# A change to a kernel

A Trainium2 kernel in raw Bass. Each change is traced through the code before it is run; then its result is given, and at the end why.

## The inputs

From the reference program:

~~~python
kernel_name = 'mk_hybrid_d2_jaxref_r8_969c8b'
~~~

The reference program's inputs, by name, type and shape:

~~~text
L0_attn_a_x: float32 [16, 256, 128]
L0_attn_a_w_aq: float32 [128, 8, 128]
L0_attn_a_w_ak: float32 [128, 8, 128]
L0_attn_a_w_av: float32 [128, 8, 128]
L0_attn_a_w_ao: float32 [8, 128, 128]
L0_attn_b_W_qkv: float32 [128, 3072]
L0_attn_b_b_qkv: float32 [3072]
L0_attn_b_W_out: float32 [1024, 128]
L0_attn_b_b_out: float32 [128]
L0_ffn_ln1_w: float32 [128]
L0_ffn_ln1_b: float32 [128]
L0_ffn_w_qkv: float32 [128, 384]
L0_ffn_w_proj: float32 [128, 128]
L0_ffn_ln2_w: float32 [128]
L0_ffn_ln2_b: float32 [128]
L0_ffn_gate_w: float32 [128, 8]
L0_ffn_gate_b: float32 [8]
L0_ffn_w1: float32 [8, 128, 512]
L0_ffn_w2: float32 [8, 512, 128]
L1_attn_a_Wq: float32 [128, 128]
L1_attn_a_bq: float32 [128]
L1_attn_a_Wk: float32 [128, 128]
L1_attn_a_bk: float32 [128]
L1_attn_a_Wv: float32 [128, 128]
L1_attn_a_bv: float32 [128]
L1_attn_a_Wo: float32 [128, 128]
L1_attn_a_bo: float32 [128]
L1_attn_a_scale: float32 [1]
L1_attn_b_ln1_g: float32 [128]
L1_attn_b_ln1_b: float32 [128]
L1_attn_b_in_proj_w: float32 [128, 512]
L1_attn_b_conv_w: float32 [256, 1, 4]
L1_attn_b_conv_b: float32 [256]
L1_attn_b_x_proj_w: float32 [256, 32]
L1_attn_b_dt_proj_w: float32 [16, 256]
L1_attn_b_dt_proj_b: float32 [256]
L1_attn_b_A_log: float32 [256, 16]
L1_attn_b_D_skip: float32 [256]
L1_attn_b_out_proj_w: float32 [256, 128]
L1_attn_b_ln2_g: float32 [128]
L1_attn_b_ln2_b: float32 [128]
L1_attn_b_q_w: float32 [128, 128]
L1_attn_b_k_w: float32 [128, 32]
L1_attn_b_v_w: float32 [128, 32]
L1_attn_b_o_w: float32 [128, 128]
L1_attn_b_ln3_g: float32 [128]
L1_attn_b_ln3_b: float32 [128]
L1_attn_b_w1: float32 [128, 512]
L1_attn_b_w2: float32 [512, 128]
L1_attn_b_w3: float32 [128, 512]
L1_ffn_Wq: float32 [128, 128]
L1_ffn_bq: float32 [128]
L1_ffn_Wk: float32 [128, 128]
L1_ffn_bk: float32 [128]
L1_ffn_Wv: float32 [128, 128]
L1_ffn_bv: float32 [128]
L1_ffn_Wo: float32 [128, 128]
L1_ffn_bo: float32 [128]
L1_ffn_ln1_g: float32 [128]
L1_ffn_ln1_b: float32 [128]
L1_ffn_ln2_g: float32 [128]
L1_ffn_ln2_b: float32 [128]
L1_ffn_gate_w: float32 [128, 8]
L1_ffn_gate_b: float32 [8]
L1_ffn_W1: float32 [8, 128, 512]
L1_ffn_b1: float32 [8, 512]
L1_ffn_W2: float32 [8, 512, 128]
L1_ffn_b2: float32 [8, 128]
~~~

## The kernel

This version passes the check below. Parts that the changes do not touch are left out, as marked.

~~~python
from contextlib import ExitStack
import concourse.bass as bass
from concourse import mybir
import numpy as np
F32 = mybir.dt.float32
BF16 = mybir.dt.bfloat16
F32R = mybir.dt.float32r
I32 = mybir.dt.int32
U32 = mybir.dt.uint32
ALU = mybir.AluOpType
ACT = mybir.ActivationFunctionType
AX = mybir.AxisListType
P = 128
SEQS, L, D = 16, 256, 128
TILES = SEQS * L // P
QT = L // P
TURNS = SEQS // 2
# ... lines 18 to 22 left out
    def __init__(self, sem, per=1, lead=0):
        self.sem = sem
        self.per, self.lead = per, lead
    def at(self, i, k=1):
        return i * self.per + (k + self.lead)
class Chain:
    def __init__(self, eng, own, i):
        self.eng, self.own, self.i, self.n = eng, own, i, 0
    def step(self, ins):
        ins.then_inc(self.own.sem, 1)
        self.n += 1
    def settle(self):
        self.eng.wait_ge(self.own.sem, self.own.at(self.i, self.n))
# ... lines 36 to 49 left out
    def sig(name, per=1, lead=0):
        sem = nc.alloc_semaphore(prefix + name)
        held.append(sem)
        return Signal(sem, per, lead)
# ... lines 54 to 56 left out
class Norm:
    def __init__(self, sb, sig, name, tiles=GT, per=1):
# ... lines 59 to 65 left out
    def statistics(self, dve, chain, hold, src):
        for t in range(self.tiles):
            chain.step(dve.bn_stats(self.stats[:, t, :], src(t)))
        chain.settle()
        dve.sem_inc(hold, 1)
        for t in range(self.tiles):
            chain.step(dve.bn_aggr(self.mv[:, t, :], self.stats[:, t, :]))
        chain.settle()
        dve.tensor_scalar(self.ve[:], self.mv[:, :, 1], EPS, None, ALU.add).then_inc(self.var_ready.sem, 1)
# ... lines 75 to 79 left out
    def on_vector(self, dve, chain, hold, i, src, dst):
        self.statistics(dve, chain, hold, src)
# ... lines 82 to 87 left out
def await_(eng, signal, count):
    if count > 0:
        eng.wait_ge(signal.sem, count)
def small_attention(nc, core, name, *, src, norms, affine, w, q_scale, bq=None, bk=None, bv=None,
                    rope=None, causal=False, finish, out_norm=None, prefetch=None):
    H, DH = 16, 8
# ... lines 94 to 100 stand in the diff
    with ExitStack() as ctx:
        sb, ps, sig = allocator(nc, ctx, name)
        S = [ps("S0"), ps("S1")]
# ... lines 104 to 106 left out
        if rope:
            plan = {0: "h", 2: "mt1", 3: "qq", 4: "kk", 6: "v", 7: "n0", 8: "n1", 9: "mt0", 11: "on", 13: "out"}
        else:
            plan = {0: "h", 2: "mt1", 3: "qk", 5: "v", 6: "n0", 7: "n1", 9: "mt0", 10: "on", 12: "out"}
# ... lines 111 to 121 stand in the diff
        hn = sb("hn", [P, QT, D]) if norms == 2 else None
        stats = sb("stats", [P, QT, 6])
        mv = sb("mv", [P, QT, 2])
# ... lines 125 to 132 left out
        Q = sb("Q", [P, 2, 2, 4, L], F32R)
        K = sb("K", [P, 2, 2, 2, 4, L], F32R)
        Vp = sb("Vp", [P, 3, QT, H, 32])
        rowmax = sb("rowmax", [P, 2, QT, 8])
        maxparts = sb("maxparts", [P, 2, QT, P], BF16)
# ... lines 138 to 141 left out
        on = sb("on", [P, QT, D])
        onT = sb("onT", [P, L])
        fin = sb("fin", [P, QT, D]) if finish == "y_norm" else None
        ostats = sb("ostats", [P, QT, 6])
# ... lines 146 to 152 stand in the diff
        sent = [sig(f"sent{hp}", SENDS) for hp in range(2)]
        max_copied, max_sent = sig("max_copied", 2), [sig(f"max_sent{hp}", 16) for hp in range(2)]
        scored, maxed = sig("scored", 16), sig("maxed", 16)
        max_parted = sig("max_parted", 2)
        turned, exped = sig("turned", UNITS), sig("exped", UNITS)
        masked = sig("masked", UNITS)
        weighed, oT_copied = sig("weighed", 2), sig("oT_copied", 2)
# ... lines 160 to 164 left out
        def inside(n):
            return 0 <= n < SEQS
# ... lines 167 to 179 left out
            def step(self, ins):
                ins.then_inc(self.ended.sem, 1)
                self.n += 1
            def settle(self):
                self.eng.wait_ge(self.ended.sem, self.n)
        @block.sync
        def _(sp):
            if prefetch:
                prefetch(sp)
            def store(n):
                sp.wait_ge(parted.sem, parted.at(n))
                await_(sp, sent[1], sent[1].at(n, 0))
                for part in range(2):
                    for x in range(2):
                        sp.dma_start(core.bounce[x, :, part].rearrange("r i q -> r (i q)"),
# ... lines 195 to 201 stand in the diff
                sp.wait_ge(stored.sem, stored.at(n, 64))
                for lane in range(2):
                    first = 16 * hp + 8 * lane
                    for m in range(2):
                        rows = slice(32 * lane + 16 * m, 32 * lane + 16 * m + 16)
                        sp.dma_start(Q[rows, n % 2, hp].rearrange("p i q -> p (i q)").bitcast(F32),
                                     core.bounce[0, first:first + 8, m].rearrange("d i q -> d (i q)")[:, None]
                                     .to_broadcast([8, 2, 4 * L])).then_inc(sent[hp].sem, 16)
                        sp.dma_start(K[rows, n % 2, hp, lane].rearrange("p i q -> p (i q)").bitcast(F32),
                                     core.bounce[1, first:first + 8].rearrange("d b i q -> (d b) (i q)"))\
                            .then_inc(sent[hp].sem, 16)
            def send_max(n, hp):
                sp.wait_ge(max_copied.sem, max_copied.at(n, hp + 1))
                sp.dma_start(Q[64:68, n % 2, hp].rearrange("p i q -> p (i q)").bitcast(F32),
                             maxT[:, hp].bitcast(F32)).then_inc(max_sent[hp].sem, 16)
            for r in ROUNDS:
                if inside(r + 1):
                    send(r + 1, 1)
                if inside(r):
                    send_max(r, 1)
                if inside(r + 2):
                    store(r + 2)
                    send(r + 2, 0)
                if inside(r + 1):
                    send_max(r + 1, 0)
# ... lines 227 to 237 stand in the diff
                own.settle()
                await_(pool, f_made, turn_of["h", n - 1] + 1 if n else 0)
                if keeps:
                    first = [core.Y[:, n * QT + t, :] for t in range(QT)]
                else:
                    first = [yn[:, t, :] for t in range(QT)]
                for t in range(QT):
                    ins = pool.tensor_scalar(first[t], SRC[:, n * QT + t, :], mv[:, t, 0:1], rstd[:, t:t + 1],
                                             ALU.subtract, ALU.mult)
                if norms == 2:
                    own.step(ins)
                    own.step(pool.tensor_tensor(out=shift[:], in0=mv[:, :, 1], in1=rstd[:], op=ALU.mult))
                    own.settle()
                    own.step(pool.tensor_tensor(out=shift[:], in0=shift[:], in1=rstd[:], op=ALU.mult))
                    own.settle()
                    own.step(pool.tensor_scalar(shift[:], shift[:], EPS, None, ALU.add))
                    own.settle()
                    own.step(pool.tensor_tensor(out=again[:], in0=shift[:], in1=core.minus_half[:, 0:QT], op=ALU.pow))
                    own.settle()
                    for t in range(QT):
                        ins = pool.tensor_scalar(hn[:, t, :], core.Y[:, n * QT + t, :], again[:, t:t + 1], None,
                                                 ALU.mult)
                ins.then_inc(normed.sem, 1)
            def advance(n):
                if finish == "X_plus":
                    pool.wait_ge(normed.sem, normed.at(n))
                    pool.tensor_tensor(out=stream(core.X, n), in0=stream(core.X, n),
                                       in1=w["bo"][:, None, :].to_broadcast([P, QT, D]), op=ALU.add)\
                        .then_inc(advanced.sem, 1)
                elif finish == "y_norm":
                    await_(pool, f_made, turn_of["h", n] + 1)
                    pool.tensor_tensor(out=stream(core.Y, n), in0=stream(core.Y, n),
                                       in1=out_norm[1][:, None, :].to_broadcast([P, QT, D]), op=ALU.add)\
                        .then_inc(advanced.sem, 1)
            def part(n):
                if rope:
                    for x in range(2):
                        pool.wait_ge(f_taken.sem, turn_of["qk"[x] * 2, n] + 1)
                        own.step(pool.tensor_tensor(out=full[:, x, :], in0=rt[:, x, 0, :], in1=rt[:, x, 1, :],
                                                    op=ALU.add))
                    own.settle()
                    if q_scale != 1.0:
                        own.step(pool.tensor_scalar(full[:, 0, :], full[:, 0, :], q_scale, None, ALU.mult))
                        own.settle()
                else:
                    pool.wait_ge(f_taken.sem, turn_of["qk", n] + 1)
                await_(pool, stored, stored.at(n - 1, 64))
                own.step(pool.tensor_copy(parts[:, 0], full[:]))
                own.settle()
                pool.tensor_tensor(out=parts[:, 1], in0=full[:], in1=parts[:, 0], op=ALU.subtract)\
# ... lines 288 to 295 stand in the diff
                    one = rowmax[:, jp, t].rearrange("p (i l) -> p l i", l=2)
                    own.step(pool.tensor_copy(both[:, :, 0], one))
                own.settle()
                for t in range(QT):
                    both = maxparts[:, jp, t, 0:16].rearrange("p (l m i) -> p l m i", l=2, m=2)
# ... lines 301 to 307 left out
            def hide(r, first, last):
                for u in range(first, last):
                    if causal and inside(r):
                        jp, kt, m = u // 8, u // 4 % 2, u % 4
                        block_ = probT[jp][:, kt, m, :, tile(kt)]
# ... lines 313 to 349 stand in the diff
                        if affine:
                            act.activation(hT[:], F[:, 0:L], ACT.Identity, scale=affine[0], bias=affine[1])\
# ... lines 352 to 357 stand in the diff
                        await_(act, max_sent[jp], max_sent[jp].at(n, 0))
                        act.activation(maxT[:, jp, :], F[0:16, 0:L], ACT.Copy).then_inc(max_copied.sem, 1)
                        act.wait_ge(max_copied.sem, max_copied.at(n, jp + 1))
                        act.sem_inc(f_taken.sem, 1)
                    elif x == "on":
                        given(n, x)
                        await_(act, f_made, turn_of["out", n - 1] + 1 if n else 0)
                        act.activation(onT[:], F[:, 0:L], ACT.Copy).then_inc(f_taken.sem, 1)
                for jp, at in ((1, 3), (0, 13)):
                    n = r - jp
                    if u == at and inside(n):
                        act.wait_ge(weighed.sem, weighed.at(n, jp + 1))
                        await_(act, f_made, turn_of["n1", n - 1] + 1 if n else 0)
                        act.activation(oT[:, 2 * jp:2 * jp + 2, :], O[:].rearrange("p (j q) -> p j q", j=2), ACT.Copy)\
                            .then_inc(oT_copied.sem, 1)
            for r in ROUNDS:
                for u in range(SLOTS):
                    if inside(r):
# ... lines 376 to 382 left out
                    after_slot(r, u)
        @block.vector
        def _(dve):
            own = Steps(dve, dve_step)
            def statistics(n):
                for t in range(QT):
                    own.step(dve.bn_stats(stats[:, t, :], SRC[:, n * QT + t, :]))
                own.settle()
                await_(dve, normed, normed.at(n - 1))
                for t in range(QT):
                    own.step(dve.bn_aggr(mv[:, t, :], stats[:, t, :]))
                own.settle()
                dve.tensor_scalar(ve[:], mv[:, :, 1], EPS, None, ALU.add).then_inc(var_ready.sem, 1)
            def maximum(n, a):
                jp, qt, pair = a // 8, a // 4 % 2, a % 4
                dve.wait_ge(scored.sem, scored.at(n, a + 1))
                await_(dve, max_parted, max_parted.at(n - 1, jp + 1))
                dve.tensor_reduce(out=rowmax[:, jp, qt, 2 * pair:2 * pair + 2],
# ... lines 401 to 409 stand in the diff
                        dve.tensor_scalar(full[:, 0, :], F[:, 0:L], bq if bq is not None else 0.0, q_scale, ALU.add,
                                          ALU.mult)
                        dve.tensor_scalar(full[:, 1, :], F[:, L:2 * L], bk if bk is not None else 0.0, None,
                                          ALU.add).then_inc(f_taken.sem, 1)
                    elif x in ("qq", "kk"):
                        k = x == "kk"
# ... lines 416 to 418 left out
                        for m in range(2):
                            ins = dve.scalar_tensor_tensor(out=rt[:, int(k), m, :], in0=F[:, m * L:(m + 1) * L],
                                                           scalar=bias[m] if bias is not None else 0.0, in1=rope[m],
                                                           op0=ALU.add, op1=ALU.mult)
                        ins.then_inc(f_taken.sem, 1)
                    elif x == "v":
                        dve.wait_ge(f_made.sem, turn_of[x, n] + 1)
                        await_(dve, weighed, weighed.at(n - 3, 2))
                        dst = Vp[:, n % 3, :, :, 0:DH]
                        got = F[:, 0:L].rearrange("p (t h d) -> p t h d", t=QT, h=H)
                        if bv is not None:
                            dve.tensor_tensor(out=dst, in0=got,
                                              in1=bv[:].rearrange("p (h d) -> p h d", h=H)[:, None]
                                              .to_broadcast([P, QT, H, DH]), op=ALU.add).then_inc(f_taken.sem, 1)
                        else:
                            dve.tensor_copy(dst, got).then_inc(f_taken.sem, 1)
                    elif x in ("n0", "n1"):
# ... lines 436 to 439 left out
                        own.step(dve.reciprocal(rden[:, t, :], nat[:, :, DH]))
                        own.settle()
                        dve.tensor_tensor(out=on[:, t, :].rearrange("p (h d) -> p h d", h=H), in0=nat[:, :, 0:DH],
                                          in1=rden[:, t, :, None].to_broadcast([P, H, DH]), op=ALU.mult)\
# ... lines 444 to 446 left out
            def finish_out(n):
# ... lines 448 to 450 left out
                if finish != "y_norm":
                    await_(dve, normed, normed.at(n))
                    if finish == "X_plus":
# ... lines 454 to 456 left out
                dve.tensor_tensor(out=fin[:], in0=got, in1=w["bo"][:, None, :].to_broadcast([P, QT, D]),
# ... lines 458 to 466 left out
            def finish_norm(n):
# ... lines 468 to 473 left out
                for t in range(QT):
                    own.step(dve.scalar_tensor_tensor(out=core.Y[:, n * QT + t, :], in0=fin[:, t, :],
                                                      scalar=orstd[:, t:t + 1], in1=core.Y[:, n * QT + t, :],
# ... lines 477 to 493 stand in the diff
        @block.tensor
        def _(pe):
            def claim(x, n):
                await_(pe, f_taken, turn_of[x, n])
            def piece(x, n):
                if x == "h":
                    pe.wait_ge(normed.sem, normed.at(n))
                    claim(x, n)
                    for t in range(QT):
                        ins = pe.transpose(F[:, tile(t)], normed_tile(n, t), core.ident[:])
                elif x == "qk" or x == "qq" or x == "kk":
                    pe.wait_ge(f_taken.sem, turn_of["h", n] + 1)
                    claim(x, n)
                    both = {"qk": ("q", "k"), "qq": ("q", "qr"), "kk": ("k", "kr")}[x]
                    for m in range(2):
                        ins = pe.matmul(F[:, m * L:(m + 1) * L], w[both[m]], hT[:], start=True, stop=True)
                elif x == "v":
                    claim(x, n)
                    for t in range(QT):
                        ins = pe.matmul(F[:, tile(t)], hT[:, tile(t)], w["v"], start=True, stop=True)
                elif x in ("mt0", "mt1"):
                    jp = int(x[2])
                    pe.wait_ge(max_parted.sem, max_parted.at(n, jp + 1))
                    claim(x, n)
                    for t in range(QT):
                        ins = pe.matmul(F[:, tile(t)], maxparts[:, jp, t], core.ident16[:], start=True, stop=True)
                elif x in ("n0", "n1"):
                    t = int(x[1])
                    pe.wait_ge(oT_copied.sem, oT_copied.at(n, 2))
                    claim(x, n)
                    for j in range(4):
                        ins = pe.transpose(F[:, tile(j)], oT[:, j, tile(t)], core.ident[:])
                elif x == "on":
                    claim(x, n)
                    for t in range(QT):
                        ins = pe.transpose(F[:, tile(t)], on[:, t, :], core.ident[:])
                elif x == "out":
                    claim(x, n)
                    for t in range(QT):
                        ins = pe.matmul(F[:, tile(t)], onT[:, tile(t)], w["o"], start=True, stop=True)
                ins.then_inc(f_made.sem, 1)
            def score(n, a):
                jp, qt, pair = a // 8, a // 4 % 2, a % 4
                if a % 8 == 0:
                    pe.wait_ge(sent[jp].sem, sent[jp].at(n, SENDS))
                await_(pe, maxed, maxed.at(n, a - 1))
                out = S[a % 2][:].rearrange("p (j k) -> p j k", j=2)
                if causal:
                    pe.matmul(out[:, :, tile(qt)], core.ident16[:], core.causal16[:, None, :].to_broadcast([P, 2, P]),
                              start=True, stop=False, skip_group_check=True)
                ins = pe.matmul(out[:, :, 0:keys(qt)], Q[:, n % 2, jp, pair, tile(qt)],
                                K[:, n % 2, jp, :, pair, 0:keys(qt)], start=not causal, stop=True,
                                skip_group_check=causal)
                ins.then_inc(scored.sem, 1)
            def turn(n, u):
# ... lines 549 to 554 left out
                for j2 in range(2):
                    ins = pe.matmul(bank[:, j2 * L + q0:(j2 + 1) * L], K[:, n % 2, jp, j2, m, tile(kt)],
                                    Q[:, n % 2, jp, m, q0:L], start=True, stop=True)
# ... lines 558 to 563 stand in the diff
                    await_(pe, oT_copied, oT_copied.at(n, jp))
                for kt in range(QT):
                    q0 = first_query(kt)
                    for g in range(4):
                        ins = pe.matmul(O[32 * g:32 * g + 32, j2 * L + q0:(j2 + 1) * L],
                                        Vp[:, n % 3, kt, 4 * (2 * jp + j2) + g, :],
                                        probT[jp][:, kt, 2 * j2 + g // 2, g % 2, q0:L],
                                        start=kt == 0, stop=kt == QT - 1)
                if j2 == 1:
                    ins.then_inc(weighed.sem, 1)
            for r in ROUNDS:
                for u in range(SLOTS):
                    if inside(r + 1):
                        score(r + 1, u)
                    if inside(r):
                        turn(r, u)
# ... lines 580 to 588 stand in the diff
    AHEAD = 2
    HS = heads_per_step
    DH = P // HS
    SLOTS = 4
# ... lines 593 to 609 left out
    with ExitStack() as ctx:
        sb, ps, sig = allocator(nc, ctx, name)
# ... lines 612 to 619 left out
        qT = sb("qT", [P, SLOTS, GN])
        kT = sb("kT", [P, SLOTS, HS, GN])
        rt = sb("rt", [P, 2, 2, GN]) if rope else None
        V = sb("V", [P, SLOTS, GT, P])
# ... lines 624 to 631 left out
        fin = sb("fin", [P, GT, D]) if bo is not None else None
# ... lines 633 to 640 left out
        ready = {x: sig("ready_" + x, STEPS, 1) if rope else taken[x] for x in "qk"}
        k_zeroed = sig("k_zeroed")
        scored = sig("scored", UNITS, SLOTS * US)
# ... lines 644 to 650 left out
        pv_done = sig("pv_done", UNITS, SLOTS * US)
# ... lines 652 to 667 left out
        head = [(x, m) for m in range(STEPS, STEPS + AHEAD) for part in pieces for x in part]
        @block.sync
        def _(sp):
# ... lines 671 to 673 left out
        def _(pool):
            if rope:
                for x in "qk":
                    pool.sem_inc(ready[x].sem, ready[x].lead)
            def rotate(i, x, m):
                n = "qk".index(x)
                pool.wait_ge(taken[x].sem, taken[x].at(i, m + 1))
                pool.wait_ge(scored.sem, scored.at(i, (m + 1 - SLOTS) * US))
                dst = qT[:, m % SLOTS, :] if x == "q" else kT[:, m % SLOTS, 0, :]
                pool.tensor_tensor(out=dst, in0=rt[:, n, 0, :], in1=rt[:, n, 1, :], op=ALU.add)\
                    .then_inc(ready[x].sem, 1)
            def turn(i, first, last):
                for w_ in range(UNITS):
                    if rope:
                        for x, m in projections(w_, last):
                            if x in "qk":
# ... lines 690 to 693 left out
                    for n, (a, b) in enumerate(parts):
                        ins = pool.tensor_tensor(out=prob[:, w_ % 4, a:b], in0=prob[:, w_ % 4, a:b],
                                                 in1=rden[:, w_ % 4, n:n + 1].to_broadcast([P, b - a]), op=ALU.mult)
                    ins.then_inc(divided.sem, 1)
            ln.on_pool(pool, core, 0)
            if rope:
                for x, m in head:
                    if x in "qk":
# ... lines 702 to 704 left out
        def _(act):
            for g in (taken["h"], exped, oT_copied, yT_copied) + (() if rope else (taken["k"],)) \
                    + ((taken["v"],) if bv is None else ()):
                act.sem_inc(g.sem, g.lead)
# ... lines 709 to 713 left out
            def evacuate(i, x, m):
                if x == "k" and not rope:
                    act.wait_ge(made["k"].sem, made["k"].at(i, m + 1))
                    act.wait_ge(scored.sem, scored.at(i, (m + 1 - SLOTS) * US))
                    for j in range(HS):
                        rows = slice(j * DH, (j + 1) * DH)
                        ins = act.activation(kT[rows, m % SLOTS, j, :], bank("k", m)[rows, :], ACT.Identity,
                                             bias=bk[rows, m % STEPS:m % STEPS + 1])
                    ins.then_inc(taken["k"].sem, 1)
                if x == "v" and bv is None:
                    act.wait_ge(made["v"].sem, made["v"].at(i, m + 1))
                    act.wait_ge(pv_done.sem, pv_done.at(i, (m + 1 - SLOTS) * US))
                    act.activation(V[:, m % SLOTS], bank("v", m)[:].rearrange("p (t d) -> p t d", t=GT),
# ... lines 727 to 763 left out
        def _(dve):
            if HS == 2:
                dve.memset(kT[:], 0.0).then_inc(k_zeroed.sem, 1)
            for g in (taken["q"], taken["out"], turn_copied) + ((taken["k"],) if rope else ()) \
                    + ((taken["v"],) if bv is not None else ()) + ((biased_up,) if slopes else ()):
                dve.sem_inc(g.sem, g.lead)
# ... lines 770 to 775 left out
            def front_statistics(i, s):
                dve.tensor_copy(raw[:], core.X[:, bass.ds(i * GT + s * GT, GT), :]).then_inc(fetched.sem, 1)
                dve.wait_ge(fetched.sem, fetched.at(i, s + 1))
                ln.statistics(dve, norm_chain(i, s, 0), hold, here(raw))
            def front_apply(i, s):
# ... lines 781 to 783 left out
                dve.sem_inc(normed.sem, 1)
            def evacuate(i, x, m):
                if rope and x in "qk":
                    n = "qk".index(x)
# ... lines 788 to 791 left out
                    dve.tensor_tensor(out=rt[:, n, 0, :].rearrange("p (s q) -> p s q", s=2), in0=psum,
                                      in1=cos[:, None, :].to_broadcast([P, 2, L]), op=ALU.mult)
                    for lo, hi in ((0, P // 2), (P // 2, 0)):
                        ins = dve.tensor_tensor(
                            out=rt[lo:lo + P // 2, n, 1, :].rearrange("p (s q) -> p s q", s=2),
                            in0=psum[hi:hi + P // 2],
                            in1=sin[hi:hi + P // 2, None, :].to_broadcast([P // 2, 2, L]), op=ALU.mult)
                    ins.then_inc(taken[x].sem, 1)
                elif x == "q":
                    dve.wait_ge(made["q"].sem, made["q"].at(i, m + 1))
                    dve.wait_ge(scored.sem, scored.at(i, (m + 1 - SLOTS) * US))
                    dve.tensor_scalar(qT[:, m % SLOTS, :], bank("q", m)[:], bq[:, m % STEPS:m % STEPS + 1], q_scale,
                                      ALU.add, ALU.mult).then_inc(taken["q"].sem, 1)
                elif x == "v" and bv is not None:
                    cols = slice(m % STEPS * P, (m % STEPS + 1) * P)
                    dve.wait_ge(made["v"].sem, made["v"].at(i, m + 1))
                    dve.wait_ge(pv_done.sem, pv_done.at(i, (m + 1 - SLOTS) * US))
                    dve.tensor_tensor(out=V[:, m % SLOTS], in0=bank("v", m)[:].rearrange("p (t d) -> p t d", t=GT),
                                      in1=bv[:, None, cols].to_broadcast([P, GT, P]),
# ... lines 811 to 833 left out
            def tail(i, s):
# ... lines 835 to 837 left out
                if bo is None:
                    dve.tensor_tensor(out=onto, in0=got, in1=onto, op=ALU.add).then_inc(taken["out"].sem, 1)
                    return
                dve.tensor_tensor(out=fin[:], in0=got, in1=bo[:, None, :].to_broadcast([P, GT, D]),
# ... lines 842 to 845 left out
                dve.sem_inc(hold, 1)
# ... lines 847 to 871 left out
        def _(pe):
            for g in (scored, turned, pv_done, projected):
                pe.sem_inc(g.sem, g.lead)
# ... lines 875 to 903 left out
            def score(i, w_):
                m, s, j = unit(w_)
                if w_ % US == 0:
                    for x in "qk":
# ... lines 908 to 912 left out
                for t, (a, b) in enumerate(parts):
                    ins = pe.matmul(S[w_ % 2][:, a:b], qT[:, m % SLOTS, s * L + t * P:s * L + (t + 1) * P],
                                    kT[:, m % SLOTS, j, s * L:s * L + b - a], start=True, stop=bool(slopes))
# ... lines 916 to 925 left out
            def weigh(i, w_):
# ... lines 927 to 931 left out
                out = O[m % 2][j * DH:(j + 1) * DH, :]
                cols = slice(j * DH, (j + 1) * DH)
                pe.matmul(out[:, s * L:(s + 1) * L], V[:, m % SLOTS, s * QT, cols], probT[:, w_ % 4, 0:L],
                          start=True, stop=False)
                pe.matmul(out[:, s * L + P:(s + 1) * L], V[:, m % SLOTS, s * QT + 1, cols], probT[:, w_ % 4, L:WIDE],
# ... lines 937 to 981 left out
def experts(nc, core, name, *, affine, normed_in, w_loaded, gate, gate_b, act_fn, top, b1=None, b2=None,
# ... lines 983 to 988 left out
    with ExitStack() as ctx:
        sb, ps, sig = allocator(nc, ctx, name)
        F = [ps("F0"), ps("F1")]
        LB, RB = ps("L"), ps("R")
        H = [ps("H0"), ps("H1")]
# ... lines 994 to 1007 left out
        before = sb("before", [P, E])
# ... lines 1009 to 1028 left out
        b1s = sb("b1s", [P, 3, FC]) if b1 is not None else None
        b2_all = sb("b2_all", [P, E, D]) if b2 is not None else None
        biased = sb("biased", [P, 2, D]) if b2 is not None else None
# ... lines 1032 to 1040 left out
        cleared, var_ready, rstd_ready = sig("cleared"), sig("var_ready"), sig("rstd_ready")
# ... lines 1042 to 1062 left out
        SENDS = 16 * GT * top
        def group(buf, g):
            return buf[:, g * GT:(g + 1) * GT, :]
        def sent_before(g):
            return SENDS * (g // 2)
# ... lines 1068 to 1070 left out
        def _(sp):
            if prefetch:
                prefetch(sp)
            if b2 is not None:
                sp.dma_start(b2_all[:], b2.rearrange("(o e) d -> o e d", o=1).to_broadcast([P, E, D])).then_inc(b2_in.sem, 16)
            sp.wait_ge(offsets_made.sem, 1)
            for b in range(2):
                sp.wait_ge(rows_sent[b].sem, SENDS * GROUPS // 2)
# ... lines 1079 to 1092 left out
        def _(pool):
            pool.memset(rows[:, :, :, :, D + 1:D + 2], 1.0).then_inc(cleared.sem, 1)
# ... lines 1095 to 1118 left out
            for j in range(NT):
# ... lines 1120 to 1123 left out
                if j % 4 == 1 and j // 4 < GROUPS:
# ... lines 1125 to 1135 left out
                    pool.sem_inc(streamed.sem, 1)
# ... lines 1137 to 1142 left out
        def _(act):
# ... lines 1144 to 1183 left out
        def _(dve):
            steps = 0
            def step(ins):
                nonlocal steps
                ins.then_inc(dve_step.sem, 1)
                steps += 1
            def settle():
                dve.wait_ge(dve_step.sem, steps)
# ... lines 1192 to 1203 left out
            def statistics(g):
                for t in range(GT):
                    step(dve.bn_stats(stats[:, t, :], core.Y[:, g * GT + t, :]))
                settle()
                for t in range(GT):
                    step(dve.bn_aggr(mv[:, t, :], stats[:, t, :]))
                settle()
                await_(dve, rstd_ready, g)
                dve.tensor_scalar(ve[:], mv[:, :, 1], EPS, None, ALU.add).then_inc(var_ready.sem, 1)
# ... lines 1213 to 1219 left out
            def route(g):
# ... lines 1221 to 1242 left out
                dve.sem_inc(chosen.sem, 1)
# ... lines 1244 to 1248 left out
            def locate(g):
# ... lines 1250 to 1258 left out
                dve.sem_inc(rows_ready.sem, 1)
# ... lines 1260 to 1336 left out
            dve.wait_ge(cleared.sem, 1)
# ... lines 1338 to 1374 left out
            def finish(g):
# ... lines 1376 to 1386 left out
                dve.sem_inc(ended_group.sem, 1)
# ... lines 1388 to 1393 left out
        def _(pe):
# ... lines 1395 to 1453 left out
def state_space(nc, core, name, *, affine, taps_from):
# ... lines 1455 to 1457 left out
    with ExitStack() as ctx:
        sb, ps, sig = allocator(nc, ctx, name)
# ... lines 1460 to 1467 left out
        ROUNDS = range(-1, TURNS + 1)
# ... lines 1469 to 1505 left out
        taps_sent, zeroed, selected, a_made = sig("taps_sent"), sig("zeroed"), sig("selected"), sig("a_made")
# ... lines 1507 to 1519 left out
        def inside(j):
            return 0 <= j < TURNS
# ... lines 1522 to 1534 left out
        def _(sp):
# ... lines 1536 to 1553 left out
        def _(pool):
            steps = 0
            def step(ins):
                nonlocal steps
                ins.then_inc(pool_step.sem, 1)
                steps += 1
                pool.wait_ge(pool_step.sem, steps)
            step(pool.memset(sel[:], 0.0))
            pool.memset(one[:], 1.0).then_inc(zeroed.sem, 1)
            pool.memset(hpad[:, :, 0:3], 0.0).then_inc(zeroed.sem, 1)
# ... lines 1564 to 1626 left out
        def _(act):
            act.activation(A[:], core.a_log[:], ACT.Exp).then_inc(a_made.sem, 1)
            act.wait_ge(zeroed.sem, 3)
            def front(x, j):
# ... lines 1631 to 1644 left out
                elif x == "silu":
                    await_(act, gated, gated.at(j - 2, CT))
                    await_(act, du_made, du_made.at(j - 2, CT))
                    for c in range(CT):
# ... lines 1649 to 1652 left out
                        act.sem_inc(taken_sem(f"x{c}", j), 1)
                    for c in range(CT):
# ... lines 1655 to 1657 left out
                        act.sem_inc(taken_sem(f"g{c}", j), 1)
# ... lines 1659 to 1665 left out
                elif x in ("abs0", "abs1"):
# ... lines 1667 to 1677 left out
                    act.sem_inc(taken_sem(x.replace("abs", "dt"), j), 1)
# ... lines 1679 to 1699 left out
        def _(dve):
            steps = 0
            def step(ins):
                nonlocal steps
                ins.then_inc(dve_step.sem, 1)
                steps += 1
            def settle():
                dve.wait_ge(dve_step.sem, steps)
            def tile(buf, j, t):
                return buf[:, j * GT + t, :]
            def statistics(j):
                for t in range(GT):
                    step(dve.bn_stats(stats[:, t, :], tile(core.X, j, t)))
                settle()
                await_(dve, again_ready, j)
                for t in range(GT):
                    step(dve.bn_aggr(mv[:, t, :], stats[:, t, :]))
                settle()
                dve.tensor_scalar(ve[:], mv[:, :, 1], EPS, None, ALU.add).then_inc(var_ready.sem, 1)
# ... lines 1719 to 1755 left out
            for r in ROUNDS:
                for w_ in range(WS):
# ... lines 1758 to 1767 left out
                    if r == -1 and w_ == 5:
                        dve.memset(dA.rearrange("p b (s q) -> p (b s) q", s=2)[:, :, 0:1], 0.0)\
                            .then_inc(zeroed.sem, 1)
# ... lines 1771 to 1773 left out
        def _(pe):
# ... lines 1775 to 1777 left out
            def piece(x, j):
# ... lines 1779 to 1783 left out
                elif x in ("x0", "x1"):
                    c = int(x[1])
                    taken(pe, "h", j)
                    if j == 0:
                        pe.wait_ge(zeroed.sem, 3)
# ... lines 1789 to 1840 left out
def gated_dense(nc, core, name, *, affine):
    FC = 4
    with ExitStack() as ctx:
        sb, ps, sig = allocator(nc, ctx, name)
# ... lines 1845 to 1867 left out
        def _(pool):
# ... lines 1869 to 1871 left out
        def _(act):
            for g in (h_taken, first_taken):
                act.sem_inc(g.sem, g.lead)
            def front(i, s):
# ... lines 1876 to 1887 left out
        def _(dve):
            for g in (multiplied, out_taken):
                dve.sem_inc(g.sem, g.lead)
            def here(buf):
                return lambda t: buf[:, t, :]
            def front(i, s):
# ... lines 1894 to 1900 left out
                dve.sem_inc(normed.sem, 1)
            def turn(i, last):
# ... lines 1903 to 1916 left out
                dve.sem_inc(hold, 1)
# ... lines 1918 to 1920 left out
        def _(pe):
            def front(i, s):
# ... lines 1923 to 1956 left out
def load(nc, core, ctx, a):
    sb, ps, sig = allocator(nc, ctx, "core_")
# ... lines 1959 to 2011 left out
    with nc.Block() as block:
        @block.sync
        def _(sp):
# ... lines 2015 to 2047 left out
        def _(dve):
            dve.memset(core.Y[:], 0.0).then_inc(y_cleared.sem, 1)
        @block.gpsimd
        def _(pool):
# ... lines 2052 to 2065 left out
def load_attention(sp, core, a, which):
    for x in "qkvo":
        sp.dma_start(core.AW[x], a[f"aw_{which}_{x}"]).then_inc(core.aw_loaded.sem, 16)
# ... lines 2069 to 2085 left out
def store(nc, core, ctx, out):
    with nc.Block() as block:
        @block.sync
        def _(sp):
# ... lines 2090 to 2092 left out
def network(nc, a, out):
    core = Core()
    with ExitStack() as ctx:
# ... lines 2096 to 2126 left out
        def l1_experts(n):
            experts(nc, core, f"e1{n}_", affine=None, normed_in=False, w_loaded=(core.moe_loaded.sem, 64),
# ... lines 2129 to 2259 left out
~~~

## The check

Each version is built for the chip and then run in the instruction-level simulator with its race detector on. The run must end, and the outputs must be finite and agree with the reference within bounds. A version can fail by a data race, a semaphore race, a deadlock, NaN or inf, wrong values, a read of memory that it has not written, or a refusal by the build. The simulator fills memory that was never written with NaN and refuses most reads of bytes that still belong to an earlier tile.

## Change 1, to the kernel above

~~~diff
--- before.py
+++ after.py
@@ -94,7 +94,7 @@
     SLOTS = 16
     UNITS = 16
     SENDS = 16 * 9
-    ZEROED = 6
+    ZEROED = (4, 3)
     SRC = core.X if src == "X" else core.Y
     DST = core.X if finish == "X_plus" else core.Y
     keeps = finish in ("y_plus", "y_norm")
@@ -111,11 +111,19 @@
         ahead = {"h": 2, "qk": 2, "qq": 2, "kk": 2, "v": 2, "mt0": 1, "mt1": 0, "n0": -1, "n1": -1, "on": -1,
                  "out": -1}
         ROUNDS = range(-3, SEQS + 1)
+        front = ("h", "qk", "qq", "kk", "v")
+        def due(r, u):
+            if r == -2 and u - 8 in plan and plan[u - 8] in front:
+                return plan[u - 8], 1
+            x = plan.get(u)
+            if x is None or not 0 <= r + ahead[x] < SEQS or (x in front and r + ahead[x] == 1):
+                return None, None
+            return x, r + ahead[x]
         turn_of, place = {}, 0
         for r in ROUNDS:
             for u in range(SLOTS):
-                if u in plan and 0 <= r + ahead[plan[u]] < SEQS:
-                    key = plan[u], r + ahead[plan[u]]
+                key = due(r, u)
+                if key[0]:
                     turn_of[key] = place
                     place += 1
         yn = None if keeps else sb("yn", [P, QT, D])
@@ -146,7 +154,7 @@
         omv = sb("omv", [P, QT, 2])
         ove = sb("ove", [P, QT])
         orstd = sb("orstd", [P, QT])
-        zeroed = sig("zeroed")
+        zeroed, cleared = [sig("zeroed0"), sig("zeroed1")], sig("cleared")
         var_ready, normed, advanced = sig("var_ready"), sig("normed"), sig("advanced")
         f_made, f_taken = sig("f_made"), sig("f_taken")
         parted, stored = sig("parted"), sig("stored", 64)
@@ -195,7 +203,8 @@
                                      parts[:, part, x].bitcast(F32)).then_inc(stored.sem, 16)
             def send(n, hp):
                 if n < 2:
-                    sp.wait_ge(zeroed.sem, ZEROED)
+                    sp.wait_ge(zeroed[0].sem, ZEROED[0])
+                    sp.wait_ge(zeroed[n].sem, ZEROED[n])
                 await_(sp, turned, turned.at(n - 2, 8 * hp + 8))
                 sp.dma_start(Q[64:68, n % 2, hp].rearrange("p i q -> p (i q)").bitcast(F32),
                              K[96:100, 0, 0, 0].rearrange("p i q -> p (i q)").bitcast(F32)).then_inc(sent[hp].sem, 16)
@@ -227,11 +236,6 @@
         @block.gpsimd
         def _(pool):
             own = Steps(pool, pool_step)
-            own.step(pool.memset(maxparts[:], 0.0))
-            own.settle()
-            own.step(pool.memset(Q[64:128].bitcast(F32), 0.0))
-            own.settle()
-            pool.sem_inc(zeroed.sem, 1)
             def normalise(n):
                 await_(pool, var_ready, var_ready.at(n))
                 own.step(pool.tensor_tensor(out=rstd[:], in0=ve[:], in1=core.minus_half[:, 0:QT], op=ALU.pow))
@@ -288,8 +292,6 @@
                     .then_inc(parted.sem, 1)
             def part_max(n, jp):
                 pool.wait_ge(maxed.sem, maxed.at(n, 8 * jp + 8))
-                if n == 0 and jp == 0:
-                    pool.wait_ge(zeroed.sem, ZEROED)
                 await_(pool, f_made, turn_of[f"mt{jp}", n - 1] + 1 if n else 0)
                 for t in range(QT):
                     both = maxparts[:, jp, t, 0:16].rearrange("p (l m i) -> p l m i", l=2, m=2)
@@ -313,37 +315,50 @@
                         pool.wait_ge(exped.sem, exped.at(r, u + 1))
                         pool.affine_select(out=block_, in_=block_, compare_op=ALU.is_ge, fill=0.0, base=0,
                                            pattern=[[0, 2], [1, P]], channel_multiplier=-1).then_inc(masked.sem, 1)
-            for r in ROUNDS:
+            normalise(0)
+            own.settle()
+            normalise(1)
+            own.settle()
+            part(0)
+            if finish in ("X_plus", "y_norm"):
+                advance(0)
+            own.settle()
+            own.step(pool.memset(maxparts[:], 0.0))
+            own.settle()
+            part(1)
+            if finish in ("X_plus", "y_norm"):
+                advance(1)
+            normalise(2)
+            for r in range(-1, SEQS + 1):
                 if inside(r):
                     part_max(r, 1)
                 hide(r, 0, 4)
-                if inside(r + 2):
+                if r >= 0 and inside(r + 2):
                     part(r + 2)
-                if inside(r + 2) and finish in ("X_plus", "y_norm"):
+                if r >= 0 and inside(r + 2) and finish in ("X_plus", "y_norm"):
                     advance(r + 2)
                 hide(r, 4, 8)
                 if inside(r + 1):
                     part_max(r + 1, 0)
                 hide(r, 8, 12)
-                if inside(r + 3):
+                if r >= 0 and inside(r + 3):
                     normalise(r + 3)
                 if out_norm and inside(r - 1):
                     out_power(r - 1)
                 hide(r, 12, 16)
         @block.scalar
         def _(act):
-            act.wait_ge(zeroed.sem, ZEROED - 4)
-            for b in range(2):
+            def ones(b):
+                act.wait_ge(zeroed[b].sem, 1)
                 for hp in range(2):
                     act.activation(K[64:68, b, hp].rearrange("p l i q -> p l (i q)"),
                                    core.pick[64:68, :, None].to_broadcast([4, 2, 4 * L]), ACT.Copy)\
-                        .then_inc(zeroed.sem, 1)
+                        .then_inc(zeroed[b].sem, 1)
             def given(n, x):
                 act.wait_ge(f_made.sem, turn_of[x, n] + 1)
             def after_slot(r, u):
-                x = plan.get(u)
-                if x is not None and inside(r + ahead[x]):
-                    n = r + ahead[x]
+                x, n = due(r, u)
+                if x:
                     if x == "h":
                         given(n, x)
                         await_(act, f_made, turn_of["v", n - 1] + 1 if n else 0)
@@ -352,6 +367,8 @@
                                 .then_inc(f_taken.sem, 1)
                         else:
                             act.activation(hT[:], F[:, 0:L], ACT.Copy).then_inc(f_taken.sem, 1)
+                        if n < 2:
+                            ones(n)
                     elif x in ("mt0", "mt1"):
                         given(n, x)
                         jp = int(x[2])
@@ -401,9 +418,8 @@
                                   in_=S[a % 2][:].rearrange("p (j k) -> p j k", j=2)[:, :, 0:keys(qt)],
                                   op=ALU.max, axis=AX.X, negate=True).then_inc(maxed.sem, 1)
             def after_slot(r, u):
-                x = plan.get(u)
-                if x is not None and inside(r + ahead[x]):
-                    n = r + ahead[x]
+                x, n = due(r, u)
+                if x:
                     if x == "qk":
                         dve.wait_ge(f_made.sem, turn_of[x, n] + 1)
                         await_(dve, parted, parted.at(n - 1))
@@ -477,17 +493,27 @@
                                                       op0=ALU.mult, op1=ALU.add))
                 own.settle()
             statistics(0)
-            dve.memset(K[:].bitcast(F32), 0.0).then_inc(zeroed.sem, 1)
-            own.step(dve.memset(Vp[:], 0.0))
+            dve.memset(K[:, 0].bitcast(F32), 0.0).then_inc(zeroed[0].sem, 1)
+            statistics(1)
+            dve.memset(Q[64:128].bitcast(F32), 0.0).then_inc(zeroed[0].sem, 1)
+            for u in range(8):
+                after_slot(-2, u)
+            dve.memset(K[:, 1].bitcast(F32), 0.0).then_inc(zeroed[1].sem, 1)
+            for u in range(8, SLOTS):
+                after_slot(-2, u)
+            statistics(2)
+            own.step(dve.memset(Vp[:, 0:2, :, :, DH:32], 0.0))
+            own.step(dve.memset(Vp[:, 2:3], 0.0))
             own.settle()
             own.step(dve.memset(Vp[:, :, :, :, DH:DH + 1], 1.0))
             own.settle()
-            for r in ROUNDS:
+            dve.sem_inc(cleared.sem, 1)
+            for r in range(-1, SEQS + 1):
                 for u in range(SLOTS):
                     if inside(r + 1):
                         maximum(r + 1, u)
                     after_slot(r, u)
-                    if u == 9 and r > -3 and inside(r + 3):
+                    if u == 9 and r >= 0 and inside(r + 3):
                         statistics(r + 3)
                     if u == 14 and out_norm and inside(r - 1):
                         finish_norm(r - 1)
@@ -558,6 +584,8 @@
                 ins.then_inc(turned.sem, 1)
             def weigh(n, jp, j2):
                 pe.wait_ge(exped.sem, exped.at(n, 8 * jp + 8))
+                if n == 0 and jp == 0 and j2 == 0:
+                    pe.wait_ge(cleared.sem, 1)
                 if causal:
                     pe.wait_ge(masked.sem, masked.at(n, 8 * jp + 8))
                 if j2 == 0:
@@ -580,9 +608,9 @@
                     for jp, at in ((1, 1), (0, 10)):
                         if u in (at, at + 1) and inside(r - jp):
                             weigh(r - jp, jp, u - at)
-                    x = plan.get(u)
-                    if x is not None and inside(r + ahead[x]):
-                        piece(x, r + ahead[x])
+                    x, n = due(r, u)
+                    if x:
+                        piece(x, n)
 def wide_attention(nc, core, name, *, heads_per_step, w, w_loaded, rope=None, bq=None, bk=None, bv=None,
                    q_scale=1.0, slopes=None, bo=None, prefetch=None):
     STEPS = 8
~~~

### Trace

1. Hunks, in order.
 - `ZEROED` becomes `(4, 3)`.
 - `due(r, u)` moves the front pieces of sequence 1 from round -1 to round -2, slots +8. `turn_of` is built from it.
 - `zeroed` splits in two and `cleared` is new.
 - `send` waits on `zeroed[0]` and `zeroed[n]`.
 - Pool loses its two leading memsets and the wait in `part_max`. It gains a prologue: normalise 0 and 1, part 0, memset `maxparts`, part 1, normalise 2.
 - ACT gets `ones(b)` after piece h.
 - DVE memsets K[:,0], Q[64:128], K[:,1] and Vp in pieces around `after_slot(-2, u)`.
 - PE waits on `cleared` before the first `weigh` and uses `due`.

2. `due`, without rope. Round -3 gives nothing. Round -2 gives h0 (u 0), qk0 (3), v0 (5), h1 (8), qk1 (11), v1 (13), turns 0 to 5. Round -1 suppresses n = 1 and gives mt0 of 0 at slot 9, turn 6. Round 0 gives h2, mt1 of 0, qk2, v2, mt0 of 1. With rope, slots 8, 11, 12, 14 carry h1, qq1, kk1, v1; n1 and mt0 at slots 8 and 9 are not inside at round -2. ACT, DVE and PE use the same function, and the last round is untouched. The table is consistent.

3. Counts. `zeroed[0]`: DVE K[:,0] 1, DVE Q 1, ACT two copies, sum 4. `zeroed[1]`: DVE 1, ACT 2, sum 3. `ones(0)` waits for 1; the DVE queue is FIFO, so the first increment is that of K[:,0], and ACT's own follow its wait. `ones` writes K[64:68, b], which lies wholly in the memset half. `send(0, ·)` needs 4, so Q[64:128] and K[96:100, 0, 0, 0] are zero by then. `send(1, ·)` needs both semaphores. These close.

4. Is anything in K, Q or Vp read unwritten? K halves 0 and 1 are both memset. Q rows 0 to 63 come from the DMAs of `send` and rows 64 to 127 from the DVE memset. Vp[:, 0:2, …, DH:32], Vp[:, 2:3] and then the ones column are settled before `dve.sem_inc(cleared.sem, 1)`. v0 and v1 write only 0:DH, so the memset spares them, and v2 comes in round 0. The first `weigh` is (0, 0, 0) at round 0, slot 10, which is the one that waits. `maxparts` is memset and settled before `part_max(0, 0)` on the same engine, and PE reads it after `max_parted`. No NaN source appears.

5. Does the prologue deadlock? DVE `statistics(1)` waits normed 1, which Pool gives after var_ready 1. Pool normalise(1) needs var_ready 2 and h0 made. Pool part(0) needs f_taken 2 (ACT h0, DVE qk0). DVE qk1 needs parted 1. Pool part(1) needs qk1 taken and stored 64; SP `store(0)` needs only parted 1. SP `send(0, 0)` needs `zeroed[0]` 4, given by ACT after h0. `send(1, 0)` needs `zeroed[1]` 3: DVE after v0, ACT after h1. `statistics(2)` needs normed 2, already reached by Pool. No cycle.

6. WAR in the shared statistics tiles: normalise(1) rewrites `rstd` only after var_ready 2, which follows DVE's wait on normed 1, hence the last reader of sequence 0. yn or hn is rewritten after h0 is made. `full` for qk1 waits `parted.at(0)` = 1. hT for h1 waits v0 made. `advance(0)` and `advance(1)` follow normed or h made. In the rope branch the waits before `rt` are left out. The printed ones hold.

7. Now `core.bounce`, which carries no index n. `store(n)` waits parted n+1 and `sent[1].at(n, 0)` = 144n, then writes. The readers of the previous contents are `send(n-1, 0)` (on `sent[0]`) and `send(n-1, 1)` (on `sent[1]`). What orders `sent[0]` of n-1 before `store(n)`? No printed line of `store` or `send` waits on `sent[0]`, and the body up to the DMA is all printed.

8. In the version before, the order came indirectly. `store(1)` needed parted 2, which needed Pool part(1), which needed DVE's qk1 at round -1, slot 3. DVE had by then passed `maximum(0, 0..3)`, waiting `scored`, and PE's `score(0, 0)` waits `sent[0]` 144. So parted 2 implied that `send(0, 0)` had ended. A middle trip, n = 5, keeps this: qk5 sits at round 3 behind `maximum(4, 0..3)`.

9. After the change qk1 runs in `after_slot(-2, 11)`, before any `maximum`. Is another path left? parted 2 depends on f_taken of qk1, on stored 64 and on Pool's own steps. f_taken of qk1 depends on PE qk1, ACT h1, `ones(0)` and v0. None of these waits on `sent[0]`. stored 64 precedes the reads of `send(0, 0)`. PE's own wait on `sent[0]` comes in round -1, which parted 2 does not require.

10. What remains is SP: `send(0, 0)`, `send(0, 1)`, then `store(1)` after `sent[1]` ≥ 144. Both sends sit on one queue. "DMA: Bandwidth & Descriptors" in the Trainium skill says that completion is not FIFO per issuing engine and that the completion semaphore is the ordering an author has. It does also say that within one queue of one SDMA engine a later completion implies that earlier reads are done. The two sends have matching shapes and so matching engine counts, so on silicon the reads would likely be over. A detector that follows semaphores has no edge from the reads of `send(0, 0)` to the write of `store(1)`. The code itself waits `sent[1]` for the same kind of overlap on the same queue.

11. The same lost edge touches `sent[0]` itself. `send(1, 0)` adds 144 more to it, and nothing now shows that PE's wait for 144 was already met by `send(0, 0)`. Increments of two sends may be in flight together, which the same page warns of. In SP's order that is later than `store(1)`.

12. Remaining places: `hide` and `part_max` cover n = 0 to 15, `normalise(r + 3)` from r = 0 covers n = 3 to 15, and `statistics` the same. `part(r + 2)` covers 2 to 15. Nothing is skipped or doubled. DVE memset on Q at partition 64 over 64 partitions through the F32 view has a form like the K memset and is legal.

13. Weighing: values, counts and liveness look sound. The fault found is the lost order between the DRAM reads of `send(0, 0)` and the writes of `store(1)`, met before the doubtful `sent[0]` count. It rests on the detector not granting read order within one SP queue, which leaves a real chance of a pass. The forecast is a data race on `core.bounce`.

Verdict before the run: it fails with a data race (chance of passing: 36 in 100).

### Result

The version failed with a semaphore race.

~~~text
SemaphoreRace: SP (I-2955) increments semaphore 118:l0att0_sent0 from 144 to 160 and is not ordered after PE (I-6330)'s wait for it >= 144, which can be met by SP (I-2925) (incremented it to 16), SP (I-2927) (incremented it to 32), SP (I-2928) (incremented it to 48), SP (I-2929) (incremented it to 64), SP (I-2930) (incremented it to 80), SP (I-2931) (incremented it to 96), SP (I-2932) (incremented it to 112), SP (I-2933) (incremented it to 128), SP (I-2934) (incremented it to 144) and also by SP (I-2927) (incremented it to 32), SP (I-2928) (incremented it to 48), SP (I-2929) (incremented it to 64), SP (I-2930) (incremented it to 80), SP (I-2931) (incremented it to 96), SP (I-2932) (incremented it to 112), SP (I-2933) (incremented it to 128), SP (I-2934) (incremented it to 144) and this update: on hardware the wait may pass after either.
~~~

## Trying a fix

Step 11 found this: SP's `send(1, 0)` raises `l0att0_sent0` from 144 to 160, unordered with PE's wait for 144. `store` must await `sent[0]` as it awaits `sent[1]`; placed there, the wait also covers the `core.bounce` reads of steps 7 to 10.

~~~diff
--- before.py
+++ after.py
@@ -197,4 +197,5 @@
             def store(n):
                 sp.wait_ge(parted.sem, parted.at(n))
+                await_(sp, sent[0], sent[0].at(n, 0))
                 await_(sp, sent[1], sent[1].at(n, 0))
                 for part in range(2):
~~~

`store(1)` now waits for all nine DMAs of `send(0, 0)`, 144 in all, so `send(1, 0)` is ordered after the increments that PE's wait counted, and the bounce writes come after the reads. At `store(n)` SP has already issued `send(n - 1, 0)`, so no cycle arises; `store(0)` has count 0 and skips the wait. The remaining risk is a later fault in the left-out rope or output lines, where the early front pieces may have lost another indirect order. Chance of passing: 83 in 100.

The patched version passed the check.

The run confirms that the added wait closes the reported order; the patched version was not run on a chip. The patch cures the fault. Right before `send(1, 0)` the wait would have settled the count too, but not the bounce writes, which no message named, so that hazard is not proven. What is given up is any overlap of `store(1)` with `send(0, 0)`; from `store(2)` on, `parted` already implied that order. The moved front pieces stay.

## Why change 1 failed

The rule for a semaphore that DMAs raise: an increment that a wait did not count must be ordered after that wait, or after the increments that it did count. Here it was ordered after neither, since `turned.at(-1, 8)` is -8, so that `await_` in `send` emits nothing.

Before the change `parted` 2 came through qk1 at round -1, slot 3, behind `maximum(0, 0..3)` and so behind PE's wait. `due` moved qk1 to `after_slot(-2, 11)`.

Chip: unclear. The message says that hardware may pass after either set. The DMA page warns of shared semaphores, yet its strongly ordered increments, with `sent[1]` already at 144 on the same queue, suggest that `send(0, 0)` had landed.

The trace in hindsight. Steps 8 and 9 found the lost order, and step 11 named this fault: "nothing now shows that PE's wait for 144 was already met". Steps 11 and 13 then ranked it below a race on `core.bounce` because "In SP's order that is later than `store(1)`", and called it "doubtful". That assumed that the checker reports in issue order and grants no read order between two sends of one queue. Neither was checked, and step 10 itself cited the page's statement that earlier reads are done.

The semaphore case needed no such assumption: the first DMA of `send` increments before `sp.wait_ge(stored.sem, ...)`, and its guard on the consumer is void for n = 1. Step 3 closed the `zeroed` counts correctly but did not ask this of `sent`.

The bounce reuse was not reported. The claim in step 10 that there is no edge, and with it the fault named in step 13, is not borne out: within one ring a later packet's write comes after an earlier packet's read, and the DMAs of `send(0, 1)`, which `sent[1]` counts, have the shapes of those of `send(0, 0)`. That rule does not order the earlier increments of `sent[0]`, which are writes. The patched version orders the bounce reuse in any case, since `store` now waits for both `sent` semaphores of n - 1.

To carry over. When a change moves work earlier in a pipeline, check each cumulative DMA semaphore for its first reuse: the next round's first increment must be ordered after the consumer's wait or after the increments which that wait counted, and a guard like `turned.at(n - 2, ...)` vanishes while its count is not positive.
